# A change to a kernel

A Trainium2 kernel in Tile for eight cores. Each change is traced through the code before it is run; then its result is given, and at the end why.

## The inputs

From the reference program:

~~~python
kernel_name = 'mk_xattn_ffn_d2_seqx_r4_e722a4'
~~~

The reference program's inputs, by name, type and shape, before any split over the cores:

~~~text
x: bfloat16 [4, 512, 512]
ctx_1024: bfloat16 [4, 512, 256]
fside_BxSx2_0: bfloat16 [4, 512, 2]
L0_xattn_Wq: bfloat16 [128, 256]
L0_xattn_bq: bfloat16 [128]
L0_xattn_Wk: bfloat16 [128, 256]
L0_xattn_bk: bfloat16 [128]
L0_ffn_router_weight: bfloat16 [512]
L0_ffn_router_bias: bfloat16 [1]
L0_ffn_w1: bfloat16 [512, 2048]
L0_ffn_b1: bfloat16 [2048]
L0_ffn_w2: bfloat16 [2048, 512]
L0_ffn_b2: bfloat16 [512]
L1_xattn_Wq: bfloat16 [512, 512]
L1_xattn_Wkv: bfloat16 [256, 1024]
L1_xattn_Wout: bfloat16 [512, 512]
L1_xattn_bout: bfloat16 [512]
L1_ffn_weight: bfloat16 [512, 512]
L1_ffn_bias: bfloat16 [512]
~~~

## The kernel

This version passes the check below.

~~~python
import numpy as np
import concourse.bass as bass
from concourse import mybir
from concourse.libnrt import PhysicalAddress, get_dma_mask_from_physical, logical_to_physical_core_id
A = mybir.AluOpType
F = mybir.ActivationFunctionType
AX = mybir.AxisListType
BF = mybir.dt.bfloat16
F32 = mybir.dt.float32
EPS = 1e-5
MAGIC = 12582912.0
def input_shard_spec():
    return {
        "x": (("core_a", "core_b"), "hbm", None),
        "ctx_1024": (("core_a", "core_b"), None, None),
        "fside_BxSx2_0": (("core_a", "core_b"), None, None),
    }
def route_to_rank0(arm, rank):
    base = arm.logical - arm.logical % 8
    dst = logical_to_physical_core_id(base, arm.node_id_4, trn_type="TRN2")
    src = logical_to_physical_core_id(base + rank, arm.node_id_4, trn_type="TRN2")
    return PhysicalAddress.from_phys(dst, node_id=arm.node_id_4), get_dma_mask_from_physical(src, dst)
def kernel(tc, ins, outs):
    nc = tc.nc
    out = outs[0]
    x_in = ins["x"][0]
    ctx_in = ins["ctx_1024"][0]
    pos_in = ins["fside_BxSx2_0"][0]
    bf_np = mybir.dt.np(BF)
    ident_np = np.eye(128, dtype=np.float32).astype(bf_np)
    freqs = 10000.0 ** (-np.arange(4, dtype=np.float64) / 4.0) / (2.0 * np.pi)
    f8 = np.repeat(freqs, 2)
    sgn = np.tile(np.array([-1.0, 1.0]), 4)
    cst = np.zeros((128, 36), np.float32)
    cst[:, 0:16] = np.tile(f8 * sgn, 2)[None]
    cst[:, 16:32] = np.tile(f8, 2)[None]
    for i in range(4):
        cst[:, 32 + i] = (np.arange(128) // 16) % 4 == i
    ident_d = nc.inline_tensor(ident_np, name="ident_c")
    cst_d = nc.inline_tensor(cst, name="cst_c")
    pid = nc.vector.partition_id()
    ENG = mybir.EngineType
    with (
        tc.sbuf_pool(name="sb", bufs=1) as sb,
        tc.sbuf_pool(name="wk", bufs=2) as wk,
        tc.sbuf_pool(name="pt", bufs=3) as ptp,
        tc.psum_pool(name="lg", bufs=2) as lgp,
        tc.psum_pool(name="mm", bufs=3) as mmp,
        tc.psum_pool(name="avp", bufs=1) as avp,
    ):
        def mm_ps(dt=F32):
            return mmp.tile([128, 512] if dt == F32 else [128, 1024], dt, name="mm")
        def lg_ps():
            return lgp.tile([128, 1024], F32, name="lg")
        def vcopy(d, s):
            nc.vector.tensor_copy(d, s)
        def acopy(d, s):
            nc.scalar.copy(d, s)
        cstt = sb.tile([128, 36], F32, name="cstt")
        pos = sb.tile([128, 4, 2], BF, name="pos")
        ident = sb.tile([128, 128], BF, name="ident")
        ctx_sb = sb.tile([128, 4, 256], BF, name="ctx_sb")
        wqk = sb.tile([128, 2, 256], BF, name="wqk")
        bqk = sb.tile([128, 2], BF, name="bqk")
        x_sb = sb.tile([128, 2, 512], BF, name="x_sb")
        wkv = sb.tile([128, 2, 1024], BF, name="wkv")
        w1 = sb.tile([128, 4, 2048], BF, name="w1")
        b1r = sb.tile([16, 128], BF, name="b1r")
        bc = sb.tile([128, 4, 512], BF, name="bc")
        rb = sb.tile([128, 1], BF, name="rb")
        w2 = sb.tile([128, 16, 512], BF, name="w2")
        wq1 = sb.tile([128, 4, 512], BF, name="wq1")
        wl = sb.tile([128, 4, 512], BF, name="wl")
        wout = sb.tile([128, 4, 512], BF, name="wout")
        every = [sb.tile([128, 2, 8, 256], BF, name=f"every{t}") for t in range(2)]
        mine = [sb.tile([128, 512], BF, name=f"mine{t}") for t in range(2)]
        ov = out.rearrange("b (h t p) d -> p t (b h) d", h=2, t=2)
        with (tc.collective(replica_groups=[list(range(8))], shared_outs=[every[0][:], every[1][:]], sems=4) as cc,
              tc.manual_schedule(engines={ENG.PE, ENG.Activation, ENG.SP, ENG.DVE, ENG.Pool})):
            nc.sync.dma_start(out=ctx_sb[:], in_=ctx_in.rearrange("(k p) c -> p k c", p=128))
            nc.scalar.dma_start(out=ident[:], in_=ident_d[:, :])
            nc.scalar.dma_start(out=wqk[:, 1, :], in_=ins["L0_xattn_Wk"][:, :])
            nc.sync.dma_start(out=wqk[:, 0, :], in_=ins["L0_xattn_Wq"][:, :])
            nc.scalar.dma_start(out=pos[:], in_=pos_in.rearrange("(k p) c -> p k c", p=128))
            nc.scalar.dma_start(out=cstt[:], in_=cst_d[:, :])
            nc.scalar.preload_act_table(F.Exp)
            nc.gpsimd.dma_start(out=bqk[:, 1:2], in_=ins["L0_xattn_bk"][:].unsqueeze(1))
            nc.gpsimd.dma_start(out=bqk[:, 0:1], in_=ins["L0_xattn_bq"][:].unsqueeze(1))
            nc.sync.dma_start(out=wkv[:, :, 512:1024], in_=ins["L1_xattn_Wkv"].rearrange("(k p) c -> p k c", p=128)[:, :, 512:1024])
            nc.sync.dma_start(out=x_sb[:], in_=x_in.rearrange("(t p) d -> p t d", p=128))
            nc.sync.dma_start(out=wkv[:, :, 0:512], in_=ins["L1_xattn_Wkv"].rearrange("(k p) c -> p k c", p=128)[:, :, 0:512])
            nc.gpsimd.dma_start(out=b1r[:], in_=ins["L0_ffn_b1"].rearrange("(j p) -> j p", p=128))
            nc.gpsimd.dma_start(out=rb[:], in_=ins["L0_ffn_router_bias"][:].partition_broadcast(128))
            nc.gpsimd.dma_start(out=bc[:, 3, :], in_=ins["L0_ffn_router_weight"][:].partition_broadcast(128))
            for k in range(4):
                nc.sync.dma_start(out=w1[:, k, :], in_=ins["L0_ffn_w1"][k * 128:(k + 1) * 128, :])
            nc.sync.dma_start(out=bc[:, 0, :], in_=ins["L0_ffn_b2"][:].partition_broadcast(128))
            for k in range(4):
                nc.sync.dma_start(out=w2[:, 4 * k:4 * k + 4, :], in_=ins["L0_ffn_w2"][k * 512:(k + 1) * 512, :].rearrange("(k p) c -> p k c", p=128))
            nc.sync.dma_start(out=wq1[:], in_=ins["L1_xattn_Wq"].rearrange("(k p) c -> p k c", p=128))
            nc.sync.dma_start(out=bc[:, 1, :], in_=ins["L1_xattn_bout"][:].partition_broadcast(128))
            nc.sync.dma_start(out=wl[:], in_=ins["L1_ffn_weight"].rearrange("(k p) c -> p k c", p=128))
            nc.sync.dma_start(out=wout[:], in_=ins["L1_xattn_Wout"].rearrange("(k p) c -> p k c", p=128))
            nc.sync.dma_start(out=bc[:, 2, :], in_=ins["L1_ffn_bias"][:].partition_broadcast(128))
            neghalf = sb.tile([128, 1], F32, name="neghalf")
            nc.vector.memset(neghalf[:], -0.5)
            ones_f = sb.tile([128, 128], F32, name="ones_f")
            nc.vector.memset(ones_f[:], 1.0 / (512.0 * 512.0))
            vp = sb.tile([128, 4, 32, 18], BF, name="vp")
            nc.gpsimd.memset(vp[:, :, :, 16:18], 1.0)
            def transpose_to(ps, srcs, o=0):
                for i, s in enumerate(srcs):
                    nc.tensor.transpose(ps[:, o + i * 128:o + (i + 1) * 128], s, ident[:])
            def ln_st(pieces, tag):
                n = len(pieces)
                st = wk.tile([128, n, 6], F32, name="st_" + tag)
                for i, s in enumerate(pieces):
                    nc.vector.bn_stats(st[:, i, :], s)
                return st, tag
            def ln_ag(st, tag):
                mv = wk.tile([128, 2], F32, name="mv_" + tag)
                rs = wk.tile([128, 1], F32, name="rs_" + tag)
                nm = wk.tile([128, 1], F32, name="nm_" + tag)
                nc.vector.bn_aggr(mv[:], st[:])
                nc.vector.tensor_scalar_add(mv[:, 1:2], mv[:, 1:2], EPS)
                nc.gpsimd.tensor_tensor(rs[:], mv[:, 1:2], neghalf[:], op=A.pow)
                return mv, rs, nm
            def ln_s(pieces, tag):
                return ln_ag(*ln_st(pieces, tag))
            def ln_f(mv, rs, nm):
                nc.vector.tensor_scalar(nm[:], mv[:, 0:1], rs[:], -1.0, op0=A.mult, op1=A.mult)
                return rs, nm
            def ln_a(pieces, tag):
                return ln_f(*ln_s(pieces, tag))
            def ln_h(src, rs, nm, h, act=True):
                nc.vector.tensor_scalar(h[:, 0:256], src[:, 0:256], rs[:], nm[:], op0=A.mult, op1=A.add)
                if act:
                    nc.scalar.activation(h[:, 256:512], src[:, 256:512], F.Identity, bias=nm[:], scale=rs[:])
                else:
                    nc.vector.tensor_scalar(h[:, 256:512], src[:, 256:512], rs[:], nm[:], op0=A.mult, op1=A.add)
            def ln_t(h, hT, act=True):
                hTf = hT.rearrange("p a b -> p (a b)")
                if not act:
                    ps = mm_ps(BF)
                    transpose_to(ps, [h[:, i * 128:(i + 1) * 128] for i in range(4)])
                    vcopy(hTf, ps[:, 0:512])
                    return
                for o in range(2):
                    ps = mm_ps(BF)
                    transpose_to(ps, [h[:, (2 * o + i) * 128:(2 * o + i + 1) * 128] for i in range(2)])
                    (acopy if o else vcopy)(hTf[:, 256 * o:256 * o + 256], ps[:, 0:256])
            def ln_b(src, rs, nm, h, hT, act=True):
                ln_h(src, rs, nm, h, act)
                ln_t(h, hT, act)
            ctxT = sb.tile([128, 2, 512], BF, name="ctxT")
            wqkT = sb.tile([128, 4, 128], BF, name="wqkT")
            for j in range(2):
                ps = mm_ps(BF)
                transpose_to(ps, [ctx_sb[:, k, j * 128:(j + 1) * 128] for k in range(4)])
                (vcopy if j == 0 else acopy)(ctxT[:, j, :], ps[:, 0:512])
            wps = mm_ps(BF)
            transpose_to(wps, [wqk[:, 1, j * 128:(j + 1) * 128] for j in range(2)])
            vcopy(wqkT[:, 2:4, :].rearrange("p a b -> p (a b)"), wps[:, 0:256])
            posf = sb.tile([128, 4, 2], F32, name="posf")
            ang = sb.tile([128, 4, 2, 16], F32, name="ang")
            kk = sb.tile([128, 4, 2, 16], F32, name="kk")
            sc = sb.tile([128, 4, 2, 16], BF, name="sc")
            scq = sb.tile([128, 2, 2, 16], BF, name="scq")
            bqkf = sb.tile([128, 2], F32, name="bqkf")
            nc.vector.tensor_copy(bqkf[:], bqk[:])
            h0 = sb.tile([128, 2, 512], BF, name="h0")
            h0T = sb.tile([128, 2, 4, 128], BF, name="h0T")
            qkT = sb.tile([128, 2, 512], BF, name="qkT")
            for i in (1, 0):
                ps = mm_ps()
                for j in range(2):
                    nc.tensor.matmul(ps[:], lhsT=wqkT[:, 2 * i + j, :], rhs=ctxT[:, j, :], start=j == 0, stop=j == 1)
                if i == 1:
                    nc.vector.tensor_scalar(qkT[:, i, :], ps[:], bqkf[:, i:i + 1], None, op0=A.add)
                    wps = mm_ps(BF)
                    transpose_to(wps, [wqk[:, 0, j * 128:(j + 1) * 128] for j in range(2)])
                    acopy(wqkT[:, 0:2, :].rearrange("p a b -> p (a b)"), wps[:, 0:256])
                else:
                    nc.scalar.activation(qkT[:, i, :], ps[:], F.Identity, bias=bqkf[:, i:i + 1])
            kraw = sb.tile([128, 4, 512], BF, name="kraw")
            kro = sb.tile([128, 4, 512], BF, name="kro")
            ksw = sb.tile([128, 4, 512], BF, name="ksw")
            kr = sb.tile([128, 4, 512], BF, name="kr")
            def kv_mm(ps, k, v):
                for j in range(2):
                    nc.tensor.matmul(ps, lhsT=ctxT[:, j, k * 128:(k + 1) * 128], rhs=wkv[:, j, 512 * v:512 * v + 512], start=j == 0, stop=j == 1)
            def v_ev(ps, k, eng):
                (vcopy if eng else acopy)(vp[:, k, :, 0:16], ps.rearrange("p (h e) -> p h e", h=32))
            def k_ev(ps, k):
                nc.scalar.copy(kraw[:, k, :], ps)
            def rope(eng, dst, sw, src, cs):
                n = src.shape[1]
                eng[0].tensor_tensor(dst, src, cs[:, 0, :].unsqueeze(1).to_broadcast([128, n, 16]), op=A.mult)
                s4 = src.rearrange("p h (a b) -> p h a b", b=2)
                w4 = sw.rearrange("p h (a b) -> p h a b", b=2)
                c4 = cs[:, 1, :].rearrange("p (a b) -> p a b", b=2)
                for b in range(2):
                    eng[1].tensor_tensor(w4[:, :, :, b], s4[:, :, :, 1 - b], c4[:, :, b].unsqueeze(1).to_broadcast([128, n, 8]), op=A.mult)
            def k_rope(k):
                v = lambda a: a.rearrange("p (h e) -> p h e", h=32)
                rope((nc.vector, nc.gpsimd), v(kro[:, k, :]), v(ksw[:, k, :]), v(kraw[:, k, :]), sc[:, k])
                nc.vector.tensor_tensor(kro[:, k, :], kro[:, k, :], ksw[:, k, :], op=A.add)
            def k_T(k, eng):
                ps = mm_ps(BF)
                transpose_to(ps, [kro[:, k, c * 128:(c + 1) * 128] for c in range(4)])
                (vcopy if eng else acopy)(kr[:, :, k * 128:(k + 1) * 128], ps[:, 0:512].rearrange("p (c n) -> p c n", c=4))
            attT = sb.tile([128, 4, 512], BF, name="attT")
            en = [lg_ps() for _ in range(2)]
            eps_ = [en[m // 2][:, 512 * (m % 2):512 * (m % 2) + 512] for m in range(4)]
            v0 = mm_ps()
            kv_mm(v0[:], 0, 1)
            en.append(None)
            for m in range(4):
                nc.tensor.matmul(eps_[m], lhsT=qkT[:, 0, m * 128:(m + 1) * 128], rhs=qkT[:, 1, :], start=True, stop=True)
            ats = [sb.tile([128, 512], BF, name=f"at{m}") for m in range(4)]
            nms = [wk.tile([128, 1], F32, name=f"nm{m}") for m in range(4)]
            sms = [wk.tile([128, 1], F32, name=f"sm{m}") for m in range(4)]
            xps = [None, None]
            atp = [None] * 4
            def at_max(m):
                nc.vector.tensor_reduce(nms[m][:], eps_[m], axis=AX.X, op=A.max, negate=True)
            def at_exp(m):
                nc.scalar.activation(ats[m][:], eps_[m], F.Exp, bias=nms[m][:], accum_out=sms[m][:])
            def at_norm(m):
                nc.vector.reciprocal(sms[m][:], sms[m][:])
                nc.vector.tensor_scalar_mul(ats[m][:], ats[m][:], sms[m][:])
            def at_T(m):
                atp[m] = mm_ps(BF)
                transpose_to(atp[m], [ats[m][:, n * 128:(n + 1) * 128] for n in range(4)])
            def at_copy(m, eng):
                (vcopy if eng else acopy)(attT[:, :, m * 128:(m + 1) * 128], atp[m][:, 0:512].rearrange("p (a b) -> p a b", a=4))
            def h0_apply(t):
                nc.vector.tensor_scalar(h0[:, t, :], x_sb[:, t, :], l0[t][1][:], l0[t][2][:], op0=A.mult, op1=A.add)
            def h0_T(t):
                ps = mm_ps(BF)
                transpose_to(ps, [h0[:, t, i * 128:(i + 1) * 128] for i in range(4)])
                acopy(h0T[:, t].rearrange("p a b -> p (a b)"), ps[:, 0:512])
            def x1_id(t):
                xps[t] = avp.tile([128, 512], F32, name="av") if t == 0 else mm_ps()
                nc.tensor.matmul(xps[t][:], lhsT=ident[:], rhs=x_sb[:, t, :], start=True, stop=False, skip_group_check=True)
            def x1_mm(m, t):
                for n in range(4):
                    nc.tensor.matmul(xps[t][:, m * 128:(m + 1) * 128], lhsT=h0T[:, t, n, :], rhs=attT[:, n, m * 128:(m + 1) * 128],
                                     start=False, stop=n == 3, skip_group_check=True)
            b1c = sb.tile([128, 16], F32, name="b1c")
            l0 = [ln_s([x_sb[:, t, :]], "l0") for t in range(2)]
            nc.gpsimd.tensor_copy(posf[:], pos[:])
            for s in range(2):
                nc.gpsimd.tensor_tensor(
                    ang[:, :, s].rearrange("p c (a b) -> p c a b", a=2),
                    cstt[:, 16 - 16 * s:32 - 16 * s].rearrange("p (a b) -> p a b", a=2).unsqueeze(1).to_broadcast([128, 4, 2, 8]),
                    posf[:].unsqueeze(3).to_broadcast([128, 4, 2, 8]), op=A.mult)
            nc.gpsimd.tensor_scalar(ang[:, :, 0, :], ang[:, :, 0, :], 0.25, None, op0=A.add)
            nc.gpsimd.tensor_scalar(kk[:], ang[:], MAGIC, -MAGIC, op0=A.add, op1=A.add)
            nc.gpsimd.tensor_tensor(ang[:], ang[:], kk[:], op=A.subtract)
            at_max(0)
            ln_f(*l0[0])
            h0_apply(0)
            v_ev(v0[:], 0, 0)
            at_exp(0)
            at_max(1)
            h0_T(0)
            at_exp(1)
            bps = mm_ps(BF)
            nc.tensor.transpose(bps[:, 0:16], b1r[:], ident[0:16, 0:16])
            at_norm(0)
            at_max(2)
            at_norm(1)
            x1_id(0)
            at_T(0)
            at_exp(2)
            vps = lg_ps()
            for i in range(2):
                kv_mm(vps[:, 512 * i:512 * i + 512], 1 + i, 1)
            at_max(3)
            nc.vector.tensor_copy(b1c[:], bps[:, 0:16])
            at_copy(0, 0)
            at_T(1)
            at_copy(1, 1)
            ln_f(*l0[1])
            at_exp(3)
            v_ev(vps[:, 0:512], 1, 0)
            h0_apply(1)
            at_norm(2)
            x1_mm(0, 0)
            at_T(2)
            at_copy(2, 0)
            h0_T(1)
            x1_mm(1, 0)
            at_norm(3)
            at_T(3)
            at_copy(3, 1)
            v_ev(vps[:, 512:1024], 2, 0)
            x1_mm(2, 0)
            x1_id(1)
            x1_mm(0, 1)
            x1_mm(1, 1)
            x1_mm(3, 0)
            x1_mm(2, 1)
            x1_mm(3, 1)
            nc.scalar.activation(sc[:], ang[:], F.Sin, scale=2.0 * np.pi * 0.9999998)
            nc.scalar.preload_act_table(F.Gelu_apprx_tanh)
            h1 = sb.tile([128, 2, 512], BF, name="h1")
            h1T = sb.tile([128, 2, 4, 128], BF, name="h1T")
            s1 = sb.tile([128, 2, 512], F32, name="s1")
            sig = sb.tile([128, 2], F32, name="sig")
            st1 = [ln_st([xps[t][:, 0:256], xps[t][:, 256:512]], "l1") for t in range(1)]
            l1 = [ln_ag(*st1[0])]
            st1.append(ln_st([xps[1][:, 0:256], xps[1][:, 256:512]], "l1"))
            kps = lg_ps()
            for i in range(2):
                kv_mm(kps[:, 512 * i:512 * i + 512], i, 0)
            ln_f(*l1[0])
            ln_b(xps[0][:], l1[0][1], l1[0][2], h1[:, 0, :], h1T[:, 0])
            l1.append(ln_ag(*st1[1]))
            k_ev(kps[:, 0:512], 0)
            k_ev(kps[:, 512:1024], 1)
            nc.vector.tensor_copy(scq[:], sc[:, bass.ds((pid & 1) * 2, 2)])
            x2 = sb.tile([128, 2, 512], F32, name="x2")
            x2b = sb.tile([128, 2, 512], BF, name="x2b")
            h2 = sb.tile([128, 2, 512], BF, name="h2")
            h2T = sb.tile([128, 2, 4, 128], BF, name="h2T")
            gT = sb.tile([128, 2, 16, 128], BF, name="gT")
            def ffn1(t, q):
                ps = mm_ps() if q == 2 else lgp.tile([128, 512], F32, name="lg")
                for jj in range(4):
                    f = 4 * q + jj
                    for k in range(4):
                        nc.tensor.matmul(ps[:, jj * 128:jj * 128 + 128], lhsT=w1[:, k, f * 128:(f + 1) * 128], rhs=h1T[:, t, k, :],
                                         start=k == 0, stop=k == 3, skip_group_check=True)
                for jj in range(4):
                    f = 4 * q + jj
                    nc.scalar.activation(gT[:, t, f, :], ps[:, jj * 128:jj * 128 + 128], F.Gelu_apprx_tanh, bias=b1c[:, f:f + 1])
            hbs = [wk.tile([128, 1], F32, name=f"hb{t}") for t in range(2)]
            def router(t):
                sco = wk.tile([128, 1], F32, name="sco")
                junk = wk.tile([128, 512], BF, name="junk")
                nc.vector.scalar_tensor_tensor(junk[:], h1[:, t, :], 1.0, bc[:, 3, :], op0=A.mult, op1=A.mult, accum_out=sco[:])
                nc.vector.tensor_scalar(hbs[t][:], sco[:], rb[:], 0.5, op0=A.add, op1=A.mult)
                nc.scalar.activation(hbs[t][:], hbs[t][:], F.Tanh)
            def resid(t):
                nc.vector.tensor_tensor(s1[:, t, :], xps[t][:], h1[:, t, :], op=A.add)
                nc.vector.tensor_scalar(sig[:, t:t + 1], hbs[t][:], 0.5, 0.5, op0=A.mult, op1=A.add)
                nc.vector.scalar_tensor_tensor(s1[:, t, :], bc[:, 0, :], sig[:, t:t + 1], s1[:, t, :], op0=A.mult, op1=A.add)
            ps2 = {}
            def ffn2_mm(t, hh, f0, f1):
                if f0 == 0:
                    ps2[t, hh] = mm_ps()
                cs = slice(256 * hh, 256 * hh + 256)
                for f in range(f0, f1):
                    nc.tensor.matmul(ps2[t, hh][:, 0:256], lhsT=gT[:, t, f, :], rhs=w2[:, f, cs], start=f == 0, stop=f == 15)
            def ffn2_out(t, hh):
                cs = slice(256 * hh, 256 * hh + 256)
                nc.vector.scalar_tensor_tensor(x2[:, t, cs], ps2[t, hh][:, 0:256], sig[:, t:t + 1], s1[:, t, cs], op0=A.mult, op1=A.add)
            qm = sb.tile([128, 2, 4, 4, 128], BF, name="qm")
            qro = sb.tile([128, 2, 512], BF, name="qro")
            qsw = sb.tile([128, 2, 512], BF, name="qsw")
            absum = sb.tile([128, 4], F32, name="absum")
            abs1 = sb.tile([128, 1], F32, name="abs1")
            wsc = sb.tile([128, 3], F32, name="wsc")
            wg = sb.tile([128, 4, 512], BF, name="wg")
            wn = sb.tile([128, 4, 512], BF, name="wn")
            def tern_a(k):
                nc.vector.tensor_reduce(absum[:, k:k + 1], wl[:, k, :], axis=AX.X, op=A.add, apply_absolute_value=True)
            def tern_b():
                sc_ps = mm_ps()
                nc.vector.tensor_reduce(abs1[:], absum[:], axis=AX.X, op=A.add)
                nc.tensor.matmul(sc_ps[:, 0:1], lhsT=ones_f[:], rhs=abs1[:], start=True, stop=True)
                nc.vector.tensor_scalar(wsc[:, 0:1], sc_ps[:, 0:1], -1.0, None, op0=A.mult)
                nc.vector.tensor_scalar(wsc[:, 1:2], sc_ps[:, 0:1], 1e-10, 0.5, op0=A.add, op1=A.mult)
                nc.vector.tensor_scalar(wsc[:, 2:3], sc_ps[:, 0:1], 1e-10, -0.5, op0=A.add, op1=A.mult)
            def tern_c(k):
                nc.vector.tensor_scalar(wg[:, k, :], wl[:, k, :], wsc[:, 1:2], None, op0=A.is_gt)
                nc.vector.scalar_tensor_tensor(wn[:, k, :], wl[:, k, :], wsc[:, 2:3], wg[:, k, :], op0=A.is_lt, op1=A.subtract)
            attn = sb.tile([128, 2, 512], BF, name="attn")
            aT = sb.tile([128, 2, 4, 128], BF, name="aT")
            qps = {}
            qps = [None, None]
            def q_mm(t, c0, c1):
                if c0 == 0:
                    qps[t] = mm_ps()
                cs = slice(128 * c0, 128 * c1)
                for k in range(4):
                    nc.tensor.matmul(qps[t][:, cs], lhsT=h2T[:, t, k, :], rhs=wq1[:, k, cs], start=k == 0, stop=k == 3, skip_group_check=True)
            def q_rope(t, c0, c1):
                v = lambda a: a[:, 128 * c0:128 * c1].rearrange("p (h e) -> p h e", e=16)
                rope((nc.vector, nc.vector), v(qro[:, t, :]), v(qsw[:, t, :]), v(qps[t][:]), scq[:, t])
                cs = slice(128 * c0, 128 * c1)
                nc.vector.tensor_tensor(qro[:, t, cs], qro[:, t, cs], qsw[:, t, cs], op=A.add)
            def q_T(t, c, both=False):
                ps = mm_ps(BF)
                transpose_to(ps, [qro[:, t, c * 128:(c + 1) * 128]])
                for i in range(4):
                    m = cstt[:, 32 + i:33 + i]
                    if both and i % 2:
                        nc.scalar.mul(qm[:, t, c, i, :], ps[:, 0:128], m)
                    else:
                        nc.vector.tensor_scalar_mul(qm[:, t, c, i, :], ps[:, 0:128], m)
            router(0)
            ffn1(0, 0)
            ln_f(*l1[1])
            ln_h(xps[1][:], l1[1][1], l1[1][2], h1[:, 1, :])
            ffn1(0, 1)
            ln_t(h1[:, 1, :], h1T[:, 1])
            k_rope(0)
            router(1)
            resid(0)
            ffn1(0, 2)
            resid(1)
            ffn1(0, 3)
            k_rope(1)
            def k_new(k):
                ps = mm_ps()
                kv_mm(ps[:], k, 0)
                k_ev(ps[:], k)
            k_new(2)
            tern_a(0)
            ffn2_mm(0, 0, 0, 16)
            ffn2_out(0, 0)
            k_new(3)
            k_rope(2)
            ffn2_mm(0, 1, 0, 16)
            tern_a(1)
            ffn2_out(0, 1)
            l2 = ln_s([x2[:, 0, 0:256], x2[:, 0, 256:512]], "l2")
            ps = mm_ps()
            kv_mm(ps[:], 3, 1)
            v_ev(ps[:], 3, 0)
            k_T(0, 1)
            ffn1(1, 0)
            ln_f(*l2)
            ln_h(x2[:, 0, :], l2[1], l2[2], h2[:, 0, :])
            k_rope(3)
            k_T(1, 1)
            ffn1(1, 1)
            ln_t(h2[:, 0, :], h2T[:, 0])
            tern_a(2)
            tern_a(3)
            ffn1(1, 2)
            q_mm(0, 0, 1)
            k_T(2, 1)
            q_rope(0, 0, 1)
            ffn1(1, 3)
            q_T(0, 0)
            nc.scalar.preload_act_table(F.Exp)
            nc.gpsimd.tensor_tensor(x2b[:, 0, :], x2[:, 0, :], bc[:, 1, :], op=A.add)
            k_T(3, 1)
            q_mm(0, 1, 4)
            q_rope(0, 1, 4)
            units = [(t, c, kc) for t in range(2) for c in range(4) for kc in range(4)]
            lgs = {}
            avs = {}
            pTs = {}
            def logits(u):
                t, c, kc = units[u]
                lg = lg_ps()
                for g in range(2):
                    nc.tensor.matmul(lg[:, 512 * g:512 * g + 512], lhsT=kr[64 * g:64 * g + 64, c, kc * 128:(kc + 1) * 128],
                                     rhs=qm[64 * g:64 * g + 64, t, c, :, :].rearrange("p i n -> p (i n)"), start=True, stop=True)
                lgs[u] = lg
            def expo(u):
                pT = ptp.tile([128, 8, 128], BF, name="pT")
                nc.scalar.activation(pT[:].rearrange("p a b -> p (a b)"), lgs[u][:], F.Exp, scale=0.25)
                pTs[u] = pT
            def av_mm(u):
                t, c, kc = units[u]
                if kc == 0:
                    avs[t, c] = avp.tile([128, 8, 64], F32, name="av")
                av = avs[t, c]
                for hl in range(8):
                    nc.tensor.matmul(av[:, hl, 0:17], lhsT=pTs[u][:, hl, :], rhs=vp[:, kc, 8 * c + hl, 0:17],
                                     start=kc == 0 and hl == 0, stop=kc == 3, skip_group_check=True)
                if kc == 3:
                    rden = wk.tile([128, 8], F32, name="rden")
                    nc.vector.reciprocal(rden[:], av[:, :, 16])
                    nc.vector.tensor_tensor(attn[:, t, c * 128:(c + 1) * 128].rearrange("p (h e) -> p h e", h=8), av[:, :, 0:16],
                                            rden[:].unsqueeze(2).to_broadcast([128, 8, 16]), op=A.mult)
            def a_T(t, cs):
                ps = mm_ps(BF)
                transpose_to(ps, [attn[:, t, c * 128:(c + 1) * 128] for c in cs])
                vcopy(aT[:, t, cs[0]:cs[-1] + 1, :].rearrange("p a b -> p (a b)"), ps[:, 0:128 * len(cs)])
            wT = sb.tile([128, 4, 512], BF, name="wT")
            def tern_d(i):
                ps = mm_ps(BF)
                transpose_to(ps, [wn[:, o, i * 128:(i + 1) * 128] for o in range(4)])
                vcopy(wT[:, i, :], ps[:, 0:512])
            x3b = sb.tile([128, 2, 512], F32, name="x3b")
            h3 = sb.tile([128, 2, 512], BF, name="h3")
            h3T = sb.tile([128, 2, 4, 128], BF, name="h3T")
            ops = {}
            def out_mm(t, cs):
                if t not in ops:
                    ops[t] = mm_ps()
                    nc.tensor.matmul(ops[t][:], lhsT=ident[:], rhs=x2b[:, t, :], start=True, stop=False)
                for c in cs:
                    nc.tensor.matmul(ops[t][:], lhsT=aT[:, t, c, :], rhs=wout[:, c, :], start=False, stop=c == 3)
            l3 = {}
            def tail_ln(t):
                l3[t] = ln_s([ops[t][:]], "l3")
            def tail_h(t, act):
                ln_f(*l3[t])
                ln_h(ops[t][:], l3[t][1], l3[t][2], h3[:, t, :], act)
            def tail_T(t, act):
                ln_t(h3[:, t, :], h3T[:, t], act)
            def x3_bias(t):
                nc.vector.tensor_tensor(x3b[:, t, :], ops[t][:], bc[:, 2, :], op=A.add)
            fps = {}
            def fin_mm(t, hh):
                fps[t, hh] = mm_ps()
                cs = slice(256 * hh, 256 * hh + 256)
                for i in range(4):
                    nc.tensor.matmul(fps[t, hh][:, 0:256], lhsT=h3T[:, t, i, :], rhs=wT[:, i, cs], start=i == 0, stop=i == 3)
                nc.vector.scalar_tensor_tensor(mine[t][:, cs], fps[t, hh][:, 0:256], wsc[:, 0:1], x3b[:, t, cs], op0=A.mult, op1=A.add)
            def gather(t):
                for arm in tc.SwitchCoreId([mybir.EngineType.Pool, mybir.EngineType.SP]):
                    rank = arm.logical % 8
                    dst, mask = route_to_rank0(arm, rank)
                    for hh in range(2):
                        cs = slice(256 * hh, 256 * hh + 256)
                        sem = cc.sems[2 * t + hh]
                        if rank:
                            cc.remote_dma(every[t][:, hh, rank, :], mine[t][:, cs], remote_sem=sem,
                                          pid=dst.pnc, routing_id=dst.rid, dma_engine_mask=mask)
                        else:
                            if hh == 0:
                                cc.wait_entry_barrier(synchronizes=[every[t][:]])
                            total = sum(bin(route_to_rank0(arm, r)[1]).count("1") for r in range(1, 8))
                            nc.sync.dma_start(out=ov[:, t, 0, cs], in_=mine[t][:, cs])
                            cc.wait_inc(sem, total, acquire=[every[t][:, hh]])
                            nc.sync.dma_start(out=ov[:, t, 1:8, cs], in_=every[t][:, hh, 1:8, :])
            L = lambda f, *a: (lambda: f(*a))
            l2b = {}
            def ln2_a():
                l2b[1] = ln_s([x2[:, 1, 0:256], x2[:, 1, 256:512]], "l2")
            def ln2_c():
                ln_t(h2[:, 1, :], h2T[:, 1], False)
            def ln2_b():
                ln_f(*l2b[1])
                ln_h(x2[:, 1, :], l2b[1][1], l2b[1][2], h2[:, 1, :], False)
                nc.gpsimd.tensor_tensor(x2b[:, 1, :], x2[:, 1, :], bc[:, 1, :], op=A.add)
            def tern_h(i, a):
                if a == 0:
                    tps[i] = mm_ps(BF)
                transpose_to(tps[i], [wn[:, o, i * 128:(i + 1) * 128] for o in (2 * a, 2 * a + 1)], 256 * a)
                if a == 1:
                    vcopy(wT[:, i, :], tps[i][:, 0:512])
            tps = {}
            fill = {
                0: [L(q_T, 0, 1), L(ffn2_mm, 1, 0, 8, 12)],
                1: [L(ffn2_mm, 1, 0, 12, 16), L(ffn2_out, 1, 0)],
                2: [L(ffn2_mm, 1, 1, 0, 5)],
                3: [L(ffn2_mm, 1, 1, 5, 10), L(q_T, 0, 2)],
                4: [L(ffn2_mm, 1, 1, 10, 16), L(ffn2_out, 1, 1), L(ln2_a)],
                5: [L(tern_b)],
                6: [L(ln2_b)],
                7: [L(q_T, 0, 3)],
                8: [L(ln2_c)],
                9: [L(a_T, 0, [0])],
                10: [L(q_mm, 1, 0, 1), L(q_mm, 1, 1, 2), L(q_rope, 1, 0, 1)],
                11: [L(q_mm, 1, 2, 4), L(q_rope, 1, 1, 4)],
                12: [L(q_T, 1, 0)],
                13: [L(q_T, 1, 1)],
                14: [L(a_T, 0, [1, 2])],
                15: [L(tern_c, 0)],
                16: [L(q_T, 1, 2)],
                17: [L(a_T, 0, [3]), L(tern_c, 1)],
                18: [L(out_mm, 0, [0])],
                19: [L(out_mm, 0, [1, 2]), L(tern_c, 2)],
                20: [L(out_mm, 0, [3]), L(tail_ln, 0), L(tern_c, 3)],
                21: [L(tern_h, 0, 0), L(tern_h, 0, 1)],
                22: [L(tail_h, 0, False), L(q_T, 1, 3)],
                23: [L(tern_h, 1, 0), L(tern_h, 1, 1)],
                24: [L(tern_h, 2, 0), L(tern_h, 2, 1)],
                25: [L(tail_T, 0, False), L(x3_bias, 0)],
                26: [L(tern_h, 3, 0), L(tern_h, 3, 1)],
                27: [L(fin_mm, 0, 0)],
                28: [L(fin_mm, 0, 1), L(gather, 0)],
                29: [L(a_T, 1, [0, 1, 2])],
                30: [L(out_mm, 1, [0, 1])],
                31: [L(out_mm, 1, [2])],
            }
            n = len(units)
            logits(0)
            ffn2_mm(1, 0, 0, 4)
            logits(1)
            ffn2_mm(1, 0, 4, 8)
            for u in range(n):
                expo(u)
                if u + 2 < n:
                    logits(u + 2)
                av_mm(u)
                for f in fill.get(u, []):
                    f()
            a_T(1, [3])
            out_mm(1, [3])
            tail_ln(1)
            tail_h(1, True)
            tail_T(1, True)
            x3_bias(1)
            fin_mm(1, 0)
            fin_mm(1, 1)
            gather(1)
~~~

## The check

Each version is built for the chip and then run in the instruction-level simulator with its race detector on. The run must end, and the outputs must be finite and agree with the reference within bounds. A version can fail by a data race, a semaphore race, a deadlock, NaN or inf, wrong values, a read of memory that it has not written, or a refusal by the build. The simulator fills memory that was never written with NaN and refuses most reads of bytes that still belong to an earlier tile. Tile gives a tile its slot at its first write; tiles of one tag take their slots in the order in which the code first writes them, while other ready work may be reordered; a deadlock over slots is found when the kernel is built.

## Change 1, to the kernel above

~~~diff
--- before.py
+++ after.py
@@ -9,6 +9,7 @@
 F32 = mybir.dt.float32
 EPS = 1e-5
 MAGIC = 12582912.0
+GUARD = 0.97 * (60.0 * 4.0) ** 2
 def input_shard_spec():
     return {
         "x": (("core_a", "core_b"), "hbm", None),
@@ -201,6 +202,11 @@
                 c4 = cs[:, 1, :].rearrange("p (a b) -> p a b", b=2)
                 for b in range(2):
                     eng[1].tensor_tensor(w4[:, :, :, b], s4[:, :, :, 1 - b], c4[:, :, b].unsqueeze(1).to_broadcast([128, n, 8]), op=A.mult)
+            gmax = {}
+            def guard_k(k):
+                gmax[k] = guard_n2(n2k[:, k:k + 1], kraw[:, k, :])
+            def guard_q(t):
+                gmax[4 + t] = guard_n2(n2[:, 1:2], qro[:, t, :])
             def k_rope(k):
                 v = lambda a: a.rearrange("p (h e) -> p h e", h=32)
                 rope((nc.vector, nc.gpsimd), v(kro[:, k, :]), v(ksw[:, k, :]), v(kraw[:, k, :]), sc[:, k])
@@ -209,6 +215,20 @@
                 ps = mm_ps(BF)
                 transpose_to(ps, [kro[:, k, c * 128:(c + 1) * 128] for c in range(4)])
                 (vcopy if eng else acopy)(kr[:, :, k * 128:(k + 1) * 128], ps[:, 0:512].rearrange("p (c n) -> p c n", c=4))
+            n2k = sb.tile([128, 4], F32, name="n2k")
+            n2 = sb.tile([128, 2], F32, name="n2")
+            n2b = sb.tile([128, 2], BF, name="n2b")
+            g1 = sb.tile([1, 2], F32, name="g1")
+            safe = [sb.tile([1, 1], mybir.dt.int32, name=f"safe{t}") for t in range(2)]
+            def guard_n2(dst, src):
+                sq = wk.tile([128, 32, 16], F32, name="sq")
+                hn = wk.tile([128, 32, 1], F32, name=f"hn{len(gmax)}")
+                nc.gpsimd.tensor_tensor(sq[:].rearrange("p h e -> p (h e)"), src, src, op=A.mult)
+                n = 8
+                while n:
+                    nc.gpsimd.tensor_tensor(sq[:, :, 0:n] if n > 1 else hn[:], sq[:, :, 0:n], sq[:, :, n:2 * n], op=A.add)
+                    n //= 2
+                return lambda: nc.vector.tensor_reduce(dst, hn[:, :, 0], axis=AX.X, op=A.max)
             attT = sb.tile([128, 4, 512], BF, name="attT")
             en = [lg_ps() for _ in range(2)]
             eps_ = [en[m // 2][:, 512 * (m % 2):512 * (m % 2) + 512] for m in range(4)]
@@ -368,14 +388,16 @@
             def tern_a(k):
                 nc.vector.tensor_reduce(absum[:, k:k + 1], wl[:, k, :], axis=AX.X, op=A.add, apply_absolute_value=True)
             def tern_b():
+                nc.vector.tensor_reduce(abs1[:], absum[:], axis=AX.X, op=A.add)
+            def tern_s():
                 sc_ps = mm_ps()
-                nc.vector.tensor_reduce(abs1[:], absum[:], axis=AX.X, op=A.add)
                 nc.tensor.matmul(sc_ps[:, 0:1], lhsT=ones_f[:], rhs=abs1[:], start=True, stop=True)
                 nc.vector.tensor_scalar(wsc[:, 0:1], sc_ps[:, 0:1], -1.0, None, op0=A.mult)
                 nc.vector.tensor_scalar(wsc[:, 1:2], sc_ps[:, 0:1], 1e-10, 0.5, op0=A.add, op1=A.mult)
                 nc.vector.tensor_scalar(wsc[:, 2:3], sc_ps[:, 0:1], 1e-10, -0.5, op0=A.add, op1=A.mult)
+            def tern_g(k):
+                nc.gpsimd.tensor_scalar(wg[:, k, :], wl[:, k, :], wsc[:, 1:2], None, op0=A.is_gt)
             def tern_c(k):
-                nc.vector.tensor_scalar(wg[:, k, :], wl[:, k, :], wsc[:, 1:2], None, op0=A.is_gt)
                 nc.vector.scalar_tensor_tensor(wn[:, k, :], wl[:, k, :], wsc[:, 2:3], wg[:, k, :], op0=A.is_lt, op1=A.subtract)
             attn = sb.tile([128, 2, 512], BF, name="attn")
             aT = sb.tile([128, 2, 4, 128], BF, name="aT")
@@ -392,15 +414,17 @@
                 rope((nc.vector, nc.vector), v(qro[:, t, :]), v(qsw[:, t, :]), v(qps[t][:]), scq[:, t])
                 cs = slice(128 * c0, 128 * c1)
                 nc.vector.tensor_tensor(qro[:, t, cs], qro[:, t, cs], qsw[:, t, cs], op=A.add)
-            def q_T(t, c, both=False):
+            def q_T(t, c):
                 ps = mm_ps(BF)
                 transpose_to(ps, [qro[:, t, c * 128:(c + 1) * 128]])
-                for i in range(4):
-                    m = cstt[:, 32 + i:33 + i]
-                    if both and i % 2:
-                        nc.scalar.mul(qm[:, t, c, i, :], ps[:, 0:128], m)
-                    else:
-                        nc.vector.tensor_scalar_mul(qm[:, t, c, i, :], ps[:, 0:128], m)
+                if t == 0 and c == 0:
+                    for i in range(4):
+                        nc.vector.tensor_scalar_mul(qm[:, t, c, i, :], ps[:, 0:128], cstt[:, 32 + i:33 + i])
+                else:
+                    qT = wk.tile([128, 128], BF, name="qT")
+                    vcopy(qT[:], ps[:, 0:128])
+                    nc.gpsimd.tensor_tensor(qm[:, t, c], qT[:].unsqueeze(1).to_broadcast([128, 4, 128]),
+                                            cstt[:, 32:36].unsqueeze(2).to_broadcast([128, 4, 128]), op=A.mult)
             router(0)
             ffn1(0, 0)
             ln_f(*l1[1])
@@ -414,6 +438,7 @@
             resid(1)
             ffn1(0, 3)
             k_rope(1)
+            guard_k(0)
             def k_new(k):
                 ps = mm_ps()
                 kv_mm(ps[:], k, 0)
@@ -424,6 +449,7 @@
             ffn2_out(0, 0)
             k_new(3)
             k_rope(2)
+            guard_k(1)
             ffn2_mm(0, 1, 0, 16)
             tern_a(1)
             ffn2_out(0, 1)
@@ -436,6 +462,8 @@
             ln_f(*l2)
             ln_h(x2[:, 0, :], l2[1], l2[2], h2[:, 0, :])
             k_rope(3)
+            guard_k(2)
+            guard_k(3)
             k_T(1, 1)
             ffn1(1, 1)
             ln_t(h2[:, 0, :], h2T[:, 0])
@@ -489,16 +517,73 @@
                 ps = mm_ps(BF)
                 transpose_to(ps, [wn[:, o, i * 128:(i + 1) * 128] for o in range(4)])
                 vcopy(wT[:, i, :], ps[:, 0:512])
+            def guard_f(t):
+                if t == 0:
+                    nc.vector.tensor_reduce(n2[:, 0:1], n2k[:], axis=AX.X, op=A.max)
+                gmax[4 + t]()
+                vcopy(n2b[:], n2[:])
+            def guard_g(t):
+                ps = mm_ps(BF)
+                for i in range(2):
+                    nc.tensor.transpose(ps[0:1, i * 128:(i + 1) * 128], n2b[:, i:i + 1], ident[:])
+                nc.vector.tensor_reduce(g1[:], ps[0:1, 0:256].rearrange("p (a n) -> p a n", a=2), axis=AX.X, op=A.max)
+                nc.vector.tensor_tensor(g1[:, 0:1], g1[:, 0:1], g1[:, 1:2], op=A.mult)
+                nc.vector.tensor_scalar(safe[t][:], g1[:, 0:1], GUARD, None, op0=A.is_le)
+            oks = {}
+            def guard_l(t):
+                oks[t] = nc.values_load(safe[t][0:1, 0:1], min_val=0, max_val=1,
+                                        skip_runtime_bounds_check_because="it is the result of a comparison, 0 or 1")
+            def fallback(t):
+                lg, tp = mm_ps(), mm_ps(BF)
+                with tc.If(oks[t] < 1):
+                    with tc.For_i(0, 4) as c:
+                        kc = wk.tile([128, 1, 512], BF, name="fkc")
+                        qc = wk.tile([128, 1, 4, 128], BF, name="fqc")
+                        vc = wk.tile([128, 4, 1, 8, 18], BF, name="fvc")
+                        vcopy(kc[:], kr[:, bass.ds(c, 1), :])
+                        vcopy(qc[:], qm[:, t, bass.ds(c, 1), :, :])
+                        vcopy(vc[:, :, 0], vp[:, :, bass.ds(c * 8, 8), :])
+                        ac = wk.tile([128, 1, 2, 4, 16], BF, name="fac")
+                        with tc.For_i(0, 4) as i:
+                            qi = wk.tile([128, 1, 128], BF, name="fqi")
+                            vi = wk.tile([128, 4, 2, 1, 18], BF, name="fvi")
+                            ai = wk.tile([128, 2, 1, 16], BF, name="fai")
+                            vcopy(qi[:], qc[:, 0, bass.ds(i, 1), :])
+                            for g in range(2):
+                                vcopy(vi[:, :, g], vc[:, :, 0, bass.ds(i + 4 * g, 1), :])
+                                nc.tensor.matmul(lg[:], lhsT=qi[64 * g:64 * g + 64, 0, :], rhs=kc[64 * g:64 * g + 64, 0, :], start=True, stop=True)
+                                nm = wk.tile([128, 1], F32, name="fnm")
+                                p = wk.tile([128, 512], BF, name="fp")
+                                pT = wk.tile([128, 4, 128], BF, name="fpT")
+                                nc.vector.tensor_reduce(nm[:], lg[:], axis=AX.X, op=A.max)
+                                nc.vector.tensor_scalar(nm[:], nm[:], -0.25, None, op0=A.mult)
+                                nc.scalar.activation(p[:], lg[:], F.Exp, bias=nm[:], scale=0.25)
+                                transpose_to(tp, [p[:, k * 128:(k + 1) * 128] for k in range(4)])
+                                vcopy(pT[:].rearrange("p a b -> p (a b)"), tp[:, 0:512])
+                                for k in range(4):
+                                    nc.tensor.matmul(lg[:, 0:17], lhsT=pT[:, k, :], rhs=vi[:, k, g, 0, 0:17], start=k == 0, stop=k == 3)
+                                rd = wk.tile([128, 1], F32, name="frd")
+                                nc.vector.reciprocal(rd[:], lg[:, 16:17])
+                                nc.vector.tensor_scalar_mul(ai[:, g, 0, :], lg[:, 0:16], rd[:])
+                            vcopy(ac[:, 0, :, bass.ds(i, 1), :], ai[:])
+                        vcopy(attn[:, t, bass.ds(c * 128, 128)], ac[:].rearrange("p o g i e -> p (o g i e)"))
+                    transpose_to(tp, [attn[:, t, c * 128:(c + 1) * 128] for c in range(4)])
+                    vcopy(aT[:, t].rearrange("p a b -> p (a b)"), tp[:, 0:512])
+                    out_start(t)
             x3b = sb.tile([128, 2, 512], F32, name="x3b")
             h3 = sb.tile([128, 2, 512], BF, name="h3")
             h3T = sb.tile([128, 2, 4, 128], BF, name="h3T")
             ops = {}
+            def out_start(t):
+                nc.tensor.matmul(ops[t][:], lhsT=ident[:], rhs=x2b[:, t, :], start=True, stop=False, skip_group_check=True)
+                for c in range(3):
+                    nc.tensor.matmul(ops[t][:], lhsT=aT[:, t, c, :], rhs=wout[:, c, :], start=False, stop=False, skip_group_check=True)
             def out_mm(t, cs):
                 if t not in ops:
                     ops[t] = mm_ps()
-                    nc.tensor.matmul(ops[t][:], lhsT=ident[:], rhs=x2b[:, t, :], start=True, stop=False)
+                    nc.tensor.matmul(ops[t][:], lhsT=ident[:], rhs=x2b[:, t, :], start=True, stop=False, skip_group_check=True)
                 for c in cs:
-                    nc.tensor.matmul(ops[t][:], lhsT=aT[:, t, c, :], rhs=wout[:, c, :], start=False, stop=c == 3)
+                    nc.tensor.matmul(ops[t][:], lhsT=aT[:, t, c, :], rhs=wout[:, c, :], start=False, stop=c == 3, skip_group_check=True)
             l3 = {}
             def tail_ln(t):
                 l3[t] = ln_s([ops[t][:]], "l3")
@@ -533,6 +618,9 @@
                             nc.sync.dma_start(out=ov[:, t, 0, cs], in_=mine[t][:, cs])
                             cc.wait_inc(sem, total, acquire=[every[t][:, hh]])
                             nc.sync.dma_start(out=ov[:, t, 1:8, cs], in_=every[t][:, hh, 1:8, :])
+            def guard_kmax():
+                for k in range(4):
+                    gmax[k]()
             L = lambda f, *a: (lambda: f(*a))
             l2b = {}
             def ln2_a():
@@ -551,35 +639,35 @@
                     vcopy(wT[:, i, :], tps[i][:, 0:512])
             tps = {}
             fill = {
-                0: [L(q_T, 0, 1), L(ffn2_mm, 1, 0, 8, 12)],
-                1: [L(ffn2_mm, 1, 0, 12, 16), L(ffn2_out, 1, 0)],
-                2: [L(ffn2_mm, 1, 1, 0, 5)],
+                0: [L(q_T, 0, 1), L(ffn2_mm, 1, 0, 8, 12), L(tern_b)],
+                1: [L(ffn2_mm, 1, 0, 12, 16), L(ffn2_out, 1, 0), L(guard_q, 0)],
+                2: [L(ffn2_mm, 1, 1, 0, 5), L(tern_s)],
                 3: [L(ffn2_mm, 1, 1, 5, 10), L(q_T, 0, 2)],
                 4: [L(ffn2_mm, 1, 1, 10, 16), L(ffn2_out, 1, 1), L(ln2_a)],
-                5: [L(tern_b)],
-                6: [L(ln2_b)],
-                7: [L(q_T, 0, 3)],
+                5: [L(q_T, 0, 3)],
+                6: [L(ln2_b), L(tern_g, 0)],
+                7: [L(guard_kmax)],
                 8: [L(ln2_c)],
-                9: [L(a_T, 0, [0])],
+                9: [L(a_T, 0, [0]), L(guard_f, 0)],
                 10: [L(q_mm, 1, 0, 1), L(q_mm, 1, 1, 2), L(q_rope, 1, 0, 1)],
-                11: [L(q_mm, 1, 2, 4), L(q_rope, 1, 1, 4)],
-                12: [L(q_T, 1, 0)],
-                13: [L(q_T, 1, 1)],
-                14: [L(a_T, 0, [1, 2])],
-                15: [L(tern_c, 0)],
-                16: [L(q_T, 1, 2)],
-                17: [L(a_T, 0, [3]), L(tern_c, 1)],
-                18: [L(out_mm, 0, [0])],
-                19: [L(out_mm, 0, [1, 2]), L(tern_c, 2)],
-                20: [L(out_mm, 0, [3]), L(tail_ln, 0), L(tern_c, 3)],
+                11: [L(q_mm, 1, 2, 4), L(guard_g, 0)],
+                12: [L(q_rope, 1, 1, 4)],
+                13: [L(q_T, 1, 0), L(tern_g, 1), L(tern_c, 0)],
+                14: [L(a_T, 0, [1, 2]), L(q_T, 1, 1), L(guard_q, 1)],
+                15: [L(q_T, 1, 2)],
+                16: [L(q_T, 1, 3), L(tern_c, 1)],
+                17: [L(a_T, 0, [3]), L(tern_g, 2)],
+                18: [L(out_mm, 0, [0]), L(guard_l, 0)],
+                19: [L(out_mm, 0, [1, 2]), L(tern_g, 3), L(tern_c, 2)],
+                20: [L(fallback, 0), L(out_mm, 0, [3]), L(tail_ln, 0), L(tern_c, 3)],
                 21: [L(tern_h, 0, 0), L(tern_h, 0, 1)],
-                22: [L(tail_h, 0, False), L(q_T, 1, 3)],
+                22: [L(tail_h, 0, False), L(guard_f, 1)],
                 23: [L(tern_h, 1, 0), L(tern_h, 1, 1)],
-                24: [L(tern_h, 2, 0), L(tern_h, 2, 1)],
+                24: [L(tern_h, 2, 0), L(tern_h, 2, 1), L(guard_g, 1)],
                 25: [L(tail_T, 0, False), L(x3_bias, 0)],
                 26: [L(tern_h, 3, 0), L(tern_h, 3, 1)],
                 27: [L(fin_mm, 0, 0)],
-                28: [L(fin_mm, 0, 1), L(gather, 0)],
+                28: [L(fin_mm, 0, 1), L(gather, 0), L(guard_l, 1)],
                 29: [L(a_T, 1, [0, 1, 2])],
                 30: [L(out_mm, 1, [0, 1])],
                 31: [L(out_mm, 1, [2])],
@@ -597,6 +685,7 @@
                 for f in fill.get(u, []):
                     f()
             a_T(1, [3])
+            fallback(1)
             out_mm(1, [3])
             tail_ln(1)
             tail_h(1, True)
~~~

### Trace

1. The diff in order.
 - `GUARD` = 0.97 · 240² is a new constant.
 - `guard_k`, `guard_q` and `guard_n2` square and sum on Pool (tags sq, hn0 to hn5), and return a deferred VectorE max into `n2k` or `n2`.
 - New small tiles: n2k, n2, n2b, g1, safe0, safe1.
 - `tern_b` is split into `tern_b` and `tern_s`, and `wg` moves to Pool in `tern_g`.
 - `q_T` keeps the VectorE masks for (0,0) only. Otherwise it copies to `qT` and masks on Pool.
 - `guard_f`, `guard_g` and `guard_l` reduce across partitions and load a flag. `fallback` holds an `If` with two nested `For_i`, using two mm slots and eleven f* tags.
 - `out_start` reopens the `ops[t]` accumulation, and `skip_group_check` is added.
 - The `fill` table is rearranged, and `fallback(1)` is added before the last `out_mm`.

2. Names. `guard_k` calls `guard_n2`, which stands later in the source, but the first call, `guard_k(0)`, comes after both definitions. In `hn = wk.tile(..., name=f"hn{len(gmax)}")` the length is read before the assignment to `gmax`, so the calls give 0, 1, 2, 3, then 4 and 5 for q. Each hn tag holds one tile, so a deferred reader never blocks a slot. `sq` has six tiles in two slots, all used on Pool only.

3. The fold: `sq` is [128,32,16]. n=8 writes 0:8 from 0:8 plus 8:16; n=4 and n=2 follow; n=1 writes `hn[:]` from columns 0 and 1, both [128,32,1]. Each Q7 core stays within its own 16 partitions, so the warning about cross-core reads on Pool does not apply. Sources are `kraw` and `qro`, both SBUF, so Pool touches no PSUM.

4. Are the sources complete? `guard_k(2)` and `guard_k(3)` follow `k_new(2)`, `k_new(3)`. `guard_q(0)` at unit 1 follows `q_rope(0, 1, 4)`. `guard_q(1)` at 14 follows `q_rope(1, 1, 4)` at 12. `guard_kmax` at 7 fills n2k columns 0 to 3; `guard_f(0)` at 9 writes n2[:,0:1] and, through `gmax[4]`, n2[:,1:2], before `vcopy(n2b[:], n2[:])`. At 22 only column 1 changes, and column 0 is retained. No unwritten byte is read.

5. `guard_g`: two transposes of [128,1] fill ps[0:1,0:256] in bf16, unit step with even starts, and the reduce reads exactly these 256 columns into g1 [1,2]. The product and `is_le` write int32 `safe[t]`. g1 is rewritten at 24, after its use at 11 on the same engine, and Tile tracks the dependences. bf16 rounding of two factors is under 1 %, within the 0.97.

6. Ternary path. `tern_b` at 0 writes abs1 from absum, complete since `tern_a(3)`. `tern_s` at 2 writes wsc. g/c pairs: (0) 6 then 13; (1) 13 then 16; (2) 17 then 19; (3) 19 then 20. `tern_h` starts at 21. Each wg row is written before `tern_c(k)` reads it; within unit 19, `tern_g, 3` is for unit 20.

7. Masks against logits. `logits(u+2)` comes before the fill in a trip. Unit 4 is issued in trip 2, q_T(0,1) in 0. Unit 8: trip 6 against 3. Unit 12: trip 10 against 5. Unit 16: trip 14 against 13. Unit 20: trip 18 against 14. Unit 24: trip 22 against 15. Unit 28: trip 26 against 16. All precede. Pool operands have shape [128,4,128] on all three sides, in SBUF.

8. Could three mm slots deadlock? Trip 2: ps2[1,1] is held and sc_ps added, two. Trip 3: ps2[1,1] and the q_T tile. Trips 10 to 12: qps[1] is held and guard_g's ps added, two. Trip 20: ops[0] is held, and `lg, tp = mm_ps(), mm_ps(BF)` take the other two. Is anything else still open? q_T ended at 16, a_T's tile at 17; their readers are earlier VectorE work, so three slots suffice. After the block tern_h needs one, once lg or tp is released at the end of the `If`. For t=1: ops[0]'s last reader is `x3_bias` at 25, fps end at 28, a_T(1,[3]) ends with its copy. Again exactly three. The attention pools are untouched inside the branch.

9. Space, in bytes per partition with 32-byte padding. Old: tiles from cstt to mine 77,568; remaining sb tiles 104,096; pT 6,144; wk 3,968; total 191,776. New: six small tiles 192; sq 4,096; hn 6·128·2 = 1,536; qT 512; f tags fkc 2,048, fqc 2,048, fvc 2,304, fac 512, fqi 512, fvi 576, fai 128, fnm 64, fp 2,048, fpT 2,048, frd 64, making 12,352. Added: 18,688. Sum 210,464, against about 208 KiB, which the Trainium skill's SBUF page gives as usable after the descriptor scratch. It fits, with about 2,400 left; a hidden reservation would not be visible here.

10. The branch itself, if taken. Head 8c+4g+i: `vi` takes vc index i+4g, and `ac` is [g,i,e], which flattens to 16·(4g+i)+e, the attn order. Matmul operands both start at partition 64g. `lg` is read by the exponential before the value matmul rewrites columns 0:17 with start at k=0. Then aT is rewritten for all four chunks, and `out_start(t)` restarts ops[t] with the residual and chunks 0 to 2; its start clears the bits for that bank, as the skill's PSUM page describes, so nothing is counted twice. Chunk 3 follows in `out_mm(t, [3])`. If not taken, chunks 0 to 2 remain from trips 18 and 19, or 30 and 31. Both paths end in the same sum.

11. Could branch and collective wait on each other? On rank 0, SP waits in `gather(0)` at `cc.wait_inc` before its `guard_l(1)` load and the second `If`. The senders' transfers depend on their own `mine` and on collective entry, not on rank 0's later work, so that wait ends. The static loop nest is bracketed by the branch, and the registers c and i are used through `bass.ds` on VectorE copies, leaving TensorE operands static.

12. Legality: `tensor_scalar` on Pool with a [P,1] pointer wsc[:,1:2] and `is_gt`. The Trainium skill does not say that Pool refuses it, and its operands are SBUF. How the builder treats tiles first written only inside the conditional is not printed.

13. Weighing: no fault found. The riskiest access is the reopened ops[t] bank across the conditional with all three mm slots in use; the `start=True` in `out_start` and the early last readers in trips 16 and 17 close it. Remaining doubt lies in the SBUF margin and in building nested loops within the branch. A pass is expected.

Verdict before the run: it passes the check (chance of passing: 75 in 100).

### Result

The version passed the check.

## Why change 1 passed

A near version deadlocked:

~~~text
concourse.bass_interp.DeadlockException: Deadlock detected!
Tile sq_660 (needed by I-661, InstTensorTensor from kernel.py::225) is waiting for a slot of tag 'sq' (without tag= or offset=, a tile's tag is its name) of pool 'wk' (bufs=2); all of that tag's slots are held by sq_551, sq_588.
If the tiles on a line above must be live at the same time, raise bufs= for their tag or give some of them another tag.
Core 0, ins I-662, InstTensorTensor from kernel.py::228 deadlocked waiting for instruction I-661, InstTensorTensor from kernel.py::225 to complete in instruction I-662
[cut]
~~~

From that version to this one:

~~~diff
--- before.py
+++ after.py
@@ -223,10 +223,11 @@
             def guard_n2(dst, src):
                 sq = wk.tile([128, 32, 16], F32, name="sq")
+                hn = wk.tile([128, 32, 1], F32, name=f"hn{len(gmax)}")
                 nc.gpsimd.tensor_tensor(sq[:].rearrange("p h e -> p (h e)"), src, src, op=A.mult)
                 n = 8
                 while n:
-                    nc.gpsimd.tensor_tensor(sq[:, :, 0:n], sq[:, :, 0:n], sq[:, :, n:2 * n], op=A.add)
+                    nc.gpsimd.tensor_tensor(sq[:, :, 0:n] if n > 1 else hn[:], sq[:, :, 0:n], sq[:, :, n:2 * n], op=A.add)
                     n //= 2
-                return lambda: nc.vector.tensor_reduce(dst, sq[:, :, 0], axis=AX.X, op=A.max)
+                return lambda: nc.vector.tensor_reduce(dst, hn[:, :, 0], axis=AX.X, op=A.max)
             attT = sb.tile([128, 4, 512], BF, name="attT")
             en = [lg_ps() for _ in range(2)]
@@ -659,8 +660,8 @@
                 18: [L(out_mm, 0, [0]), L(guard_l, 0)],
                 19: [L(out_mm, 0, [1, 2]), L(tern_g, 3), L(tern_c, 2)],
-                20: [L(fallback, 0), L(out_mm, 0, [3]), L(tail_ln, 0)],
+                20: [L(fallback, 0), L(out_mm, 0, [3]), L(tail_ln, 0), L(tern_c, 3)],
                 21: [L(tern_h, 0, 0), L(tern_h, 0, 1)],
                 22: [L(tail_h, 0, False), L(guard_f, 1)],
-                23: [L(tern_h, 1, 0), L(tern_h, 1, 1), L(tern_c, 3)],
+                23: [L(tern_h, 1, 0), L(tern_h, 1, 1)],
                 24: [L(tern_h, 2, 0), L(tern_h, 2, 1), L(guard_g, 1)],
                 25: [L(tail_T, 0, False), L(x3_bias, 0)],
~~~

The easiest place to break was the life of `sq`. `guard_k` runs at once on Pool, but the lambda that `guard_n2` returns runs only in `guard_kmax`, at unit 7. Tag `sq` has two slots for six tiles.

In the near version that lambda read `sq[:, :, 0]`, so the first two tiles stayed live until unit 7. The message shows this: `sq_660` waits while `sq_551` and `sq_588` hold both slots. These are likely the tiles of `guard_k(2)`, `guard_k(0)` and `guard_k(1)`.

The holding side follows from the code. Pool, stopped at the third `sq`, cannot reach the `qm` mask of `q_T(0, 1)` (unit 0). TensorE needs that mask in `logits(4)`, issued in trip 2 ahead of the matmul of `tern_s`. VectorE waits for that matmul (unit 2), ahead of `guard_kmax` (unit 7), whose reads would free the slots. The `A.pow` of `ln2_a` (unit 4), which `ln2_b` needs at unit 6, is a second such path, but VectorE stops before it. The cut message does not name this chain; it is read from the order of the code.

Here the last fold writes `hn[:]`, and the lambda reads `hn[:, :, 0]`. Each `sq` is then used by Pool alone and freed in Pool's own order. `name=f"hn{len(gmax)}"` gives six separate tags, so no deferred read holds a slot that another tile needs. The rule, two slots per tag with `bufs=2`, comes from the code and the message. The build found the near fault, so the near version was not run. The diff also moves `tern_c(3)` from unit 23 to unit 20. In the near version `tern_h(0, 1)` at unit 21 read `wn[:, 3, :]` before that write, a separate fault that the message does not report.

On a chip. No chip run of this version is shown, and a pass in the simulator leaves that open.

The trace in hindsight. The forecast was right. Steps 2 and 3 decided it: six separate `hn` tags, and `sq` "all used on Pool only". They did not trace the cycle that a deferred read of `sq` would close.

Step 11 is false in "SP waits in `gather(0)` at `cc.wait_inc`": that call executes nothing and holds no engine; the later `dma_start` that reads `every[t][:, hh, 1:8, :]` waits for the count. Step 11 is also false in "static loop nest": both `tc.For_i` loops are dynamic.

The space total, 210,464 bytes with about 2,400 left of about 212,800, recounts. The result settles the two doubts of step 13, the SBUF margin and building nested loops in the branch. Whether any core took the fallback is not shown. Step 12 left Pool's `is_gt` open; the build accepted it.

To carry over. When a helper issues its work now but returns a closure that reads its scratch tile later on another engine, count the tiles of that tag live until the closure runs against `bufs`. Then check whether the closure's engine first needs something queued behind the blocked write.
